# Reordering the per-tile software pipeline of the layer-1 edge loop on the scalar, tensor and vector engines, with the waits adjusted to match

A Trainium2 kernel in raw Bass, reviewed for correctness before it was run.

## The reference

~~~python
import numpy as np
import jax
import jax.numpy as jnp
def _softmax(x, axis=-1):
    return jax.nn.softmax(x, axis=axis)
def _gelu(x):
    return jax.nn.gelu(x, approximate=True)
def _silu(x):
    return jax.nn.silu(x)
def _sigmoid(x):
    return jax.nn.sigmoid(x)
def _layernorm(x, axis=-1, eps=1e-05):
    m = jnp.mean(x, axis=axis, keepdims=True)
    v = jnp.var(x, axis=axis, keepdims=True)
    return (x - m) / jnp.sqrt(v + eps)
def _scatter_add(tgt, idx, src, axis=0):
    return tgt.at[idx].add(src)
def _segment_sum(src, seg, n):
    return jax.ops.segment_sum(src, seg, n)
kernel_name = 'mk_gnn_resnorm_d2_gnn_r16_c14c93'
def setup_inputs(seed: int=0):
    np.random.seed(seed)
    _w = jnp.asarray
    def _rec_inputs():
        import jax
        import jax.numpy as jnp
        _gk = jax.random.key(seed)
        x = -0.0009044 + 1 * jax.random.normal(jax.random.fold_in(_gk, 1), (6250, 16), jnp.float32)
        src = jax.random.randint(jax.random.fold_in(_gk, 2), (200000,), 0, 6250, jnp.int32)
        dst = jnp.minimum((6250 * jax.random.uniform(jax.random.fold_in(_gk, 3), (200000,)) ** 2.0).astype(jnp.int32), 99999)
        _o = jnp.argsort(dst, stable=True)
        src = src[_o]
        dst = dst[_o]
        edge_attr_16 = -3.57403e-05 + 0.999761 * jax.random.normal(jax.random.fold_in(_gk, 12), (200000, 16), jnp.float32)
        edge_attr_8 = -5.3897e-05 + 0.999841 * jax.random.normal(jax.random.fold_in(_gk, 13), (200000, 8), jnp.float32)
        node_vec1 = -0.00472126 + 0.997171 * jax.random.normal(jax.random.fold_in(_gk, 15), (6250, 1), jnp.float32)
        return (x, src, dst, edge_attr_16, edge_attr_8, node_vec1)
    x, src, dst, edge_attr_16, edge_attr_8, node_vec1 = _rec_inputs()
    def _L0_gnn_setup():
        import jax, jax.numpy as jnp
        import numpy as np
        N_NODES = 6250
        N_EDGES = 200000
        D_NODE = 16
        D_EDGE = 8
        D_HIDDEN = 16
        key = jax.random.key(seed)
        ks = jax.random.split(key, 8)
        node_features = jax.random.normal(ks[0], (N_NODES, D_NODE), dtype=jnp.float32)
        edge_attr_e3nn = jax.random.normal(ks[1], (N_EDGES, D_EDGE), dtype=jnp.float32)
        node_attr_scalar_raw = jax.random.normal(ks[2], (N_NODES, 1), dtype=jnp.float32)
        W_msg_tp = jax.random.normal(ks[3], (D_NODE, D_EDGE, D_HIDDEN), dtype=jnp.float32)
        W_msg_lin = jax.random.normal(ks[4], (D_HIDDEN, D_HIDDEN), dtype=jnp.float32)
        W_upd_tp = jax.random.normal(ks[5], (D_NODE, D_HIDDEN, D_HIDDEN), dtype=jnp.float32)
        W_upd_lin = jax.random.normal(ks[6], (D_HIDDEN, D_NODE), dtype=jnp.float32)
        edge_index = jax.random.randint(ks[7], (2, N_EDGES), 0, N_NODES, dtype=jnp.int64)
        return {'node_features': node_features, 'edge_attr_e3nn': edge_attr_e3nn, 'node_attr_scalar_raw': node_attr_scalar_raw, 'W_msg_tp': W_msg_tp, 'W_msg_lin': W_msg_lin, 'W_upd_tp': W_upd_tp, 'W_upd_lin': W_upd_lin, 'edge_index': edge_index}
    _L0_gnn_all = _L0_gnn_setup()
    _L0_gnn_in = {k: v for k, v in _L0_gnn_all.items() if k in ('W_msg_tp', 'W_msg_lin', 'W_upd_tp', 'W_upd_lin')}
    del _L0_gnn_all
    def _L1_gnn_setup():
        import jax, jax.numpy as jnp
        import numpy as np
        N_NODES = 1875
        N_EDGES = 18750
        IN_FEATS = 16
        OUT_FEATS = 16
        EDGE_DIM = 16
        key = jax.random.key(seed)
        ks = jax.random.split(key, 8)
        feat = jax.random.normal(ks[0], (N_NODES, IN_FEATS), dtype=jnp.float32)
        efeat = jax.random.normal(ks[1], (N_EDGES, EDGE_DIM), dtype=jnp.float32)
        W_msg = jax.random.normal(ks[2], (EDGE_DIM, IN_FEATS * OUT_FEATS), dtype=jnp.float32) * 0.1
        b_msg = jnp.zeros((IN_FEATS * OUT_FEATS,), dtype=jnp.float32)
        W_attn = jax.random.normal(ks[3], (EDGE_DIM, IN_FEATS * OUT_FEATS), dtype=jnp.float32) * 0.1
        b_attn = jnp.zeros((IN_FEATS * OUT_FEATS,), dtype=jnp.float32)
        src = jax.random.randint(ks[4], (N_EDGES,), 0, N_NODES, dtype=jnp.int32)
        dst = jax.random.randint(ks[5], (N_EDGES,), 0, N_NODES, dtype=jnp.int32)
        return {'feat': feat, 'efeat': efeat, 'W_msg': W_msg, 'b_msg': b_msg, 'W_attn': W_attn, 'b_attn': b_attn, 'src': src, 'dst': dst}
    _L1_gnn_all = _L1_gnn_setup()
    _L1_gnn_in = {k: v for k, v in _L1_gnn_all.items() if k in ('W_msg', 'b_msg', 'W_attn', 'b_attn')}
    del _L1_gnn_all
    return {'x': x, 'src': src, 'dst': dst, 'edge_attr_16': edge_attr_16, 'edge_attr_8': edge_attr_8, 'node_vec1': node_vec1, 'L0_gnn_W_msg_tp': _L0_gnn_in['W_msg_tp'], 'L0_gnn_W_msg_lin': _L0_gnn_in['W_msg_lin'], 'L0_gnn_W_upd_tp': _L0_gnn_in['W_upd_tp'], 'L0_gnn_W_upd_lin': _L0_gnn_in['W_upd_lin'], 'L1_gnn_W_msg': _L1_gnn_in['W_msg'], 'L1_gnn_b_msg': _L1_gnn_in['b_msg'], 'L1_gnn_W_attn': _L1_gnn_in['W_attn'], 'L1_gnn_b_attn': _L1_gnn_in['b_attn']}
def reference(x, src, dst, edge_attr_16, edge_attr_8, node_vec1, L0_gnn_W_msg_tp, L0_gnn_W_msg_lin, L0_gnn_W_upd_tp, L0_gnn_W_upd_lin, L1_gnn_W_msg, L1_gnn_b_msg, L1_gnn_W_attn, L1_gnn_b_attn):
    import jax
    import jax.numpy as jnp
    def _L0_gnn_ref(node_features, edge_attr_e3nn, node_attr_scalar_raw, W_msg_tp, W_msg_lin, W_upd_tp, W_upd_lin, edge_index):
        import jax, jax.numpy as jnp
        import numpy as np
        N_NODES = 6250
        N_EDGES = 200000
        D_NODE = 16
        D_EDGE = 8
        D_HIDDEN = 16
        n_nodes = node_features.shape[0]
        row = edge_index[0]
        col = edge_index[1]
        norm_msg_tp = 1.0 / np.float32(np.sqrt(D_NODE * D_EDGE))
        norm_upd_tp = 1.0 / np.float32(np.sqrt(D_NODE * D_HIDDEN))
        norm_lin = 1.0 / np.float32(np.sqrt(D_HIDDEN))
        x_j = node_features[col]
        m = jnp.einsum('ei,ej,ijh->eh', x_j, edge_attr_e3nn, W_msg_tp) * norm_msg_tp
        m = jax.nn.silu(m)
        m = m @ W_msg_lin * norm_lin
        agg = jax.ops.segment_sum(m, row, num_segments=n_nodes)
        u = jnp.einsum('ni,nh,ihk->nk', node_features, agg, W_upd_tp) * norm_upd_tp
        u = jax.nn.silu(u)
        u = u @ W_upd_lin * norm_lin
        return node_features + u
    def _L1_gnn_ref(feat, efeat, W_msg, b_msg, W_attn, b_attn, src, dst):
        import jax, jax.numpy as jnp
        import numpy as np
        N_NODES = 1875
        N_EDGES = 18750
        IN_FEATS = 16
        OUT_FEATS = 16
        EDGE_DIM = 16
        N, in_f = feat.shape
        E = efeat.shape[0]
        w_m = (efeat @ W_msg + b_msg).reshape(E, in_f, -1)
        w_a = (efeat @ W_attn + b_attn).reshape(E, in_f, -1)
        h_src = feat[src][:, :, None]
        e1 = w_m * h_src
        e2 = w_a * h_src
        seg_max = jax.ops.segment_max(e2, dst, num_segments=N)
        ex = jnp.exp(e2 - seg_max[dst])
        denom = jax.ops.segment_sum(ex, dst, num_segments=N)
        attn = ex / denom[dst]
        ft = jax.ops.segment_sum(e1 * attn, dst, num_segments=N)
        return ft.sum(axis=1)
    edge_index = jnp.stack([src, dst])
    x = _layernorm(x + _L0_gnn_ref(x, edge_attr_8, node_vec1, L0_gnn_W_msg_tp, L0_gnn_W_msg_lin, L0_gnn_W_upd_tp, L0_gnn_W_upd_lin, edge_index), axis=-1)
    x = _layernorm(x + _L1_gnn_ref(x, edge_attr_16, L1_gnn_W_msg, L1_gnn_b_msg, L1_gnn_W_attn, L1_gnn_b_attn, src, dst), axis=-1)
    return x
_drawn_inputs = setup_inputs
def setup_inputs(seed=0):
    import zlib
    import numpy as np
    out = dict(_drawn_inputs(seed))
    spreads = {'L1_gnn_b_msg': (0.0, 0.1), 'L1_gnn_b_attn': (0.0, 0.1)}
    factors = {}
    for name, (base, spread) in spreads.items():
        noise = np.random.default_rng([zlib.crc32(name.encode()), seed]).standard_normal(out[name].shape)
        drawn = base * np.exp(spread * noise) if base else spread * noise
        out[name] = jnp.asarray(drawn.astype(out[name].dtype))
    for name, factor in factors.items():
        out[name] = (out[name] * factor).astype(out[name].dtype)
    return out
~~~

## The kernel before

This version passed the check below.

Parts that the change does not touch are left out, as marked.

~~~python
from contextlib import ExitStack
import concourse.bass as bass
from concourse import mybir
F32 = mybir.dt.float32
F16 = mybir.dt.float16
BF16 = mybir.dt.bfloat16
I32 = mybir.dt.int32
ALU = mybir.AluOpType
ACT = mybir.ActivationFunctionType
AX = mybir.AxisListType.X
N = 6250
E = 200000
D = 16
DE = 8
P = 125
CH = E // P
J = 8
LANES = 128
B4 = 4
ROW8, ROW16 = 1000, 2000
WORDS = 3
LO = 8
HI = -(-N // LO)
NB = -(-HI // 128)
NG = NB * LO
NPAD = NB * 128 * LO
HIP = NB * 128
C = D * D
BIG = 1.0e38
SMP = 8
SBL = CH // SMP
PL = 128
TN = -(-N // PL)
RN = 10
NEAR = 5
GP = 128
G4 = 4
NTB = 5
NT = 214
GT = 2 * NT
U = 8
MW = 15
KS = 99
EW = 51
HI3, MID2, LOW1, ONE1 = 0, 3 * D, 5 * D, 6 * D
EMPTY, NEUTRAL = GP * GT, GP * GT + 1
ROWS = GP * GT + 2
SKIP = ROWS
assert GP * GT * G4 >= E + (G4 - 1) * N and J == 2 * G4
EPS = 1e-5
FULL = N // (128 * LO)
REST = (N - FULL * 128 * LO) // LO
LAST = N - FULL * 128 * LO - REST * LO
CUT = 512
SAMPLE_STEP = 9
SEARCHES = (TN + 1) // RN
assert SEARCHES * RN == TN + 1 and PL * TN >= N and CH % SMP == 0
BLOCK_STEP = SAMPLE_STEP + 2
TOTAL_STEP = BLOCK_STEP + TN + 1 + 7
PAY_STEP = TOTAL_STEP + 6
FILL_STEP = PAY_STEP + 5
OVER_STEP = FILL_STEP + 2
KEY_STEP = OVER_STEP + 1 + 4 + 4 + 1 + 2 + 2
GROUP_STEPS = KEY_STEP + 6
def gnn(nc, x, src, dst, ea16, ea8, node_vec1, Wmt, Wml, Wut, Wul, Wm, bm, Wa, ba, out):
    ctx = ExitStack()
    with ctx:
        def sb(name, shape, dt=F32):
            return ctx.enter_context(nc.sbuf_tensor(name, shape, dt))
        def sem(name):
            return ctx.enter_context(nc.semaphore(name))
        btab = nc.dram_tensor("btab", (NPAD, DE * D), F32, kind="Internal").ap()
        x1tab = nc.dram_tensor("x1tab", (NPAD, D), F32, kind="Internal").ap()
        smax = nc.dram_tensor("smax", (ROWS, C), F32, kind="Internal").ap()
        ssum = nc.dram_tensor("ssum", (ROWS, 2 * C), F32, kind="Internal").ap()
        lasttab = nc.dram_tensor("lasttab", (NPAD,), I32, kind="Internal").ap()
        stab = nc.dram_tensor("stab", (G4 + E + G4, WORDS), I32, kind="Internal").ap()
        tab8 = nc.dram_tensor("tab8", (G4 + E + G4, DE), F32, kind="Internal").ap()
        tab16 = nc.dram_tensor("tab16", (G4 + E + G4, D), F32, kind="Internal").ap()
        etab = nc.dram_tensor("etab", (GP, NT, J * EW), I32, kind="Internal").ap()
        meta1 = nc.dram_tensor("meta1", (GP, NT, MW), I32, kind="Internal").ap()
        gtab = nc.dram_tensor("gtab", (GP * GT, 4), F32, kind="Internal").ap()
# ... lines 83 to 128 left out
        def gsb(name, shape, dt=F32):
            return groups.enter_context(nc.sbuf_tensor(name, shape, dt))
# ... lines 131 to 147 left out
        pg = groups.enter_context(nc.psum_tensor("pg", [128, 2, CUT], F32))
# ... lines 149 to 156 left out
        with ExitStack() as st:
            def tsb(name, shape, dt=F32):
                return st.enter_context(nc.sbuf_tensor(name, shape, dt))
# ... lines 160 to 198 left out
            pt = st.enter_context(nc.psum_tensor("pt", [128, 2, CUT], F32))
            pb = st.enter_context(nc.psum_tensor("pb", [128, 2, 2, CUT], F32))
            block = st.enter_context(nc.Block())
            @block.sync
            def _(sp):
                sp.dma_start(smpi[:, :], dst.rearrange("(p a e) -> p a e", p=P, a=SMP)[:, :, 0], allow_slow_non_contiguous=True).then_inc(sample_in, 16)
                sp.dma_start(srci[:, :], src.rearrange("(p e) -> p e", p=P)).then_inc(index_in, 16)
                sp.wait_ge(consts_made, 12)
# ... lines 207 to 256 left out
            def _(g):
# ... lines 258 to 287 left out
                for n in range(TN):
                    g.indirect_dma_start(gtab, bass.IndirectOffsetOnAxis(ap=gidx[:, n:n + 1], axis=0), pay[:, n, :], None,
                                         bounds_check=GP * GT - 1, oob_is_err=False).then_inc(gtab_out, 16)
            @block.vector
            def _(v):
# ... lines 293 to 384 left out
            def _(pe):
# ... lines 386 to 408 left out
                pe.wait_ge(g_step, TOTAL_STEP)
                pe.matmul(pg[:, 1, 0:1], tri[0:PL, :], ngf[:, 2, TN - 1:TN], start=True, stop=True).then_inc(g_pe, 1)
            @block.scalar
            def _(act):
                act.wait_ge(index_in, 16)
                act.copy(words[:, :, 2], srci[:, :]).then_inc(src_put, 1)
                act.wait_ge(inputs_in, 16 * (5 + 2 * LO + 4))
                act.copy(w0t[:, :].rearrange("i (h j) -> i h j", h=D),
                         w0[0:D, :].rearrange("i (j h) -> i h j", j=DE)).then_inc(w0_turned, 1)
                for s in range(NG // 4):
                    act.wait_ge(xt_made, s + 1)
                    act.copy(xt[0:D, 4 * s:4 * s + 4, :].rearrange("c g n -> c (g n)"), pt[0:D, s % 2, :]).then_inc(xt_copied, 1)
                for s in range(NG // 4):
                    act.wait_ge(b_made, s + 1)
# ... lines 423 to 431 left out
        with ExitStack() as st:
            def tsb(name, shape, dt=F32):
                return st.enter_context(nc.sbuf_tensor(name, shape, dt))
# ... lines 435 to 455 left out
            pagg = st.enter_context(nc.psum_tensor("pagg", [128, 2, CUT], F32))
# ... lines 457 to 484 left out
            G = J // G4
# ... lines 486 to 497 left out
            def _(sp):
# ... lines 499 to 534 left out
                for c in range(B4):
                    sp.wait_ge(join_out[c], 16 + 16 * ((NT + 3 - c) // B4))
                sp.wait_ge(table_cleared, 64)
            @block.gpsimd
# ... lines 539 to 566 left out
            def _(v):
                v.memset(zb[:, :], 0.0).then_inc(zeroed, 1)
                for h in range(B4):
                    v.memset(split(h, ONE1, 2 * (EW - 1)), 1.0).then_inc(ones_made, 1)
                v.sem_inc(used, 2)
                def group_words():
# ... lines 573 to 691 left out
            def _(act):
# ... lines 693 to 699 left out
                def one_tile(k, c, t):
                    h = c % 2
                    act.wait_ge(join_out[c], 16 * (t + 1))
                    act.wait_ge(words_in[c], 16 * (t + 1))
                    act.copy(joined[:, c, :, EW - 1], hl[:, c, :, 2]).then_inc(src_kept, 1)
                    act.wait_ge(features_in[c], 16 * (t + 1))
                    act.copy(split(c, HI3, MID2).rearrange("p j (a c) -> p j a c", a=3),
                             e16[:, c, :, :].unsqueeze(2).to_broadcast([LANES, J, 3, D])).then_inc(high_split, 1)
                    act.wait_ge(ohl_done, k + 1)
                    act.copy(ohx[:, h, :, :, :], ohl[:, h, :, :].unsqueeze(3).to_broadcast([LANES, J, LO, D])).then_inc(ohx_done, 1)
                    act.wait_ge(msg_done, k + 1)
                    act.activation(sact[:, h, :, :], msg[:, h, :, :], ACT.Silu, scale=float((D * DE) ** -0.5)).then_inc(act_done, 1)
                    act.activation(s1[:, h, :, :], msg[:, h, :, :], ACT.Silu, scale=float((D * DE) ** -0.5)).then_inc(act_done, 1)
                    middle(k, c)
                with act.Fori(0, NT // B4) as t:
# ... lines 715 to 719 left out
            def _(pe):
# ... lines 721 to 727 left out
                pe.wait_ge(g_step, KEY_STEP)
                pe.matmul(pg[:, 0, 0:1], shift[:, :], ends[:, 4:5], start=True, stop=True).then_inc(g_pe, 1)
                def one_tile(k, c, t):
                    h = c % 2
                    pe.wait_ge(stt_done, 3 * k + 3)
                    pe.wait_ge(ohh_done, J * k + J)
                    for i in range(J):
                        for a in range(3):
                            w = stt[:, h, a, i, :, :].rearrange("p l c -> p (l c)")
                            pe.matmul(pagg[:, 0, :], w, ohh[:, h, i, 0:CUT], start=False, stop=False, skip_group_check=True)
                            ins = pe.matmul(pagg[:, 1, 0:HI - CUT], w, ohh[:, h, i, CUT:HI], start=False, stop=False,
                                            skip_group_check=True)
                    ins.then_inc(used, 1)
                steps(pe, one_tile)
                pe.matmul(pagg[:, 0, :], zb[:, 0:128], zb[:, :], start=False, stop=True, skip_group_check=True)
                pe.matmul(pagg[:, 1, 0:HI - CUT], zb[:, 0:128], zb[:, 0:HI - CUT], start=False, stop=True,
                          skip_group_check=True).then_inc(summed, 1)
        groups.close()
        def layer_norm(v, step, base):
# ... lines 747 to 766 left out
        with ExitStack() as st:
            def tsb(name, shape, dt=F32):
                return st.enter_context(nc.sbuf_tensor(name, shape, dt))
# ... lines 770 to 774 left out
            pa = st.enter_context(nc.psum_tensor("pa", [128, 2, CUT], F32))
            pc = st.enter_context(nc.psum_tensor("pc", [128, 2, CUT], F32))
            pu = st.enter_context(nc.psum_tensor("pu", [128, 2, CUT], F32))
            pv = st.enter_context(nc.psum_tensor("pv", [128, 2, CUT], F32))
# ... lines 779 to 793 left out
            def _(pe):
                for b in range(NB):
                    ins = pe.matmul(bank(pa, b), aggt[:, b * 128:(b + 1) * 128], wlin[:, :], start=True, stop=True)
                ins.then_inc(agg_made, 1)
                for s in range(NG // 2):
                    if s >= 2:
                        pe.wait_ge(prod_done, s - 1)
                    for r in range(2):
                        ins = pe.matmul(pc[:, s % 2, r * C:(r + 1) * C], xt[:, 2 * s + r, :], wu[0:D, :], start=True, stop=True)
                    ins.then_inc(c_made, 1)
                pe.wait_ge(us_done, 1)
# ... lines 805 to 808 left out
                for b in range(NB):
                    ins = pe.matmul(bank(pv, b), ut[:, b, :], wul[:, :], start=True, stop=True)
                ins.then_inc(v_made, 1)
            @block.vector
# ... lines 813 to 842 left out
            def _(act):
                act.wait_ge(u_done, NG // 2)
                act.activation(us[:, :, :, :], u[:, :, :, :], ACT.Silu, scale=float((D * D) ** -0.5)).then_inc(us_done, 1)
                act.wait_ge(n_step, 8)
                act.activation(stat[:, 2, :], stat[:, 1, :], ACT.Sqrt).then_inc(n_root, 1)
# ... lines 848 to 853 left out
        with ExitStack() as st:
            def tsb(name, shape, dt=F32):
                return st.enter_context(nc.sbuf_tensor(name, shape, dt))
            mt = tsb("mt1", [GP, U, MW], I32)
            edge = tsb("edge", [GP, U, J, EW], I32)
            xg = tsb("xg", [GP, 4, J, D])
            et = tsb("et", [KS, 2, J, 128], BF16)
            work = tsb("work", [GP, 4, J, D, 2, D])
            state = tsb("state", [GP, 4, 6 * C])
            top = tsb("top1", [GP, 7, C])
            nident = tsb("nident", [128, 128])
            corr = tsb("corr", [GP, 4, C])
            pt = st.enter_context(nc.psum_tensor("pt1", [128, J, 128], BF16))
            gap = st.enter_context(nc.psum_tensor("gap", [128, C], F32))
            pw = st.enter_context(nc.psum_tensor("pw", [128, 4, CUT], F32))
            ps = st.enter_context(nc.psum_tensor("ps", [128, 2, CUT], F32))
            tile_in = [sem(f"l1_tile_in{q}") for q in range(U)]
            x_in = [sem(f"l1_x_in{q}") for q in range(4)]
            stored = [sem(f"l1_stored{q}") for q in range(4)]
            primed = sem("l1_primed")
            ps_zeroed = sem("l1_ps_zeroed")
            turned = sem("l1_turned")
            et_copied = sem("l1_et_copied")
            w_made = sem("l1_w_made")
            w_used = sem("l1_w_used")
            fourth_used = sem("l1_fourth_used")
            masked = sem("l1_masked")
            chain = sem("l1_chain")
            gap_done = sem("l1_gap_done")
            less = sem("l1_less")
            corr_done = sem("l1_corr_done")
            exped = sem("l1_exped")
            p_done = sem("l1_p_done")
            carried = sem("l1_carried")
            a_summed = sem("l1_a_summed")
            b_filled = sem("l1_b_filled")
            a_copied = sem("l1_a_copied")
            b_summed = sem("l1_b_summed")
            b_copied_out = sem("l1_b_copied_out")
            block = st.enter_context(nc.Block())
            H = J // 2
            MS = 5
            FIRST_NEG, SECOND_NEG, KEEP, MASKS, FORGET = 1, 2, 3, 4, 12
            def tile(t, q, off):
                m = q + off
                if isinstance(t, int) and not 0 <= U * t + m < NT:
                    return None
                return U * t + m, m % U, t + m // U
            def channels(t, a=None):
                return t.rearrange("p (i o) -> p i o", i=D) if a is None else t.rearrange("p (i a o) -> p i a o", i=D, a=a)
            def wait(eng, what, value):
                if not isinstance(value, int) or value > 0:
                    eng.wait_ge(what, value)
            def rounds(eng, body, before, after):
                for n in range(-before, U):
                    body(n // U, n % U)
                with eng.Fori(1, NT // U) as t:
                    for q in range(U):
                        body(t, q)
                for n in range(NT // U * U, NT + after):
                    body(n // U, n % U)
            def word(b, i):
                return mt[:, b, i:i + 1].bitcast(F32)
            @block.sync
            def _(sp):
                def load(n, q):
                    sp.dma_start(edge[:, q, :, :].rearrange("p j c -> p (j c)"),
                                 etab.rearrange("p t c -> p (t c)")[:, bass.ds(n * J * EW, J * EW)]).then_inc(tile_in[q], 16)
                    sp.dma_start(mt[:, q, :], meta1.rearrange("p t c -> p (t c)")[:, bass.ds(n * MW, MW)]).then_inc(tile_in[q], 16)
                def load_after(n, q):
                    sp.wait_ge(b_filled, n + 1)
                    sp.nop(nofuse=True)
                    load(n + U, q)
                def store(n, q):
                    sp.wait_ge(b_copied_out, n + 1)
                    sp.nop(nofuse=True)
                    sp.dma_start(ssum[0:GP * GT, :].rearrange("(p t) c -> p (t c)", p=GP)[:, bass.ds(n * 4 * C, 4 * C)],
                                 state[:, q % 4, 2 * C:6 * C]).then_inc(stored[q % 4], 16)
                    sp.dma_start(smax[0:GP * GT, :].rearrange("(p t) c -> p (t c)", p=GP)[:, bass.ds(n * 2 * C, 2 * C)],
                                 state[:, q % 4, 0:2 * C]).then_inc(stored[q % 4], 16)
                for q in range(U):
                    load(q, q)
                with sp.Fori(0, NT // U - 1) as t:
                    for q in range(U):
                        load_after(U * t + q, q)
                        store(U * t + q, q)
                for n in range(NT // U * U - U, NT):
                    if n + U < NT:
                        load_after(n, n % U)
                    store(n, n % U)
                for q in range(4):
                    sp.wait_ge(stored[q], 32 * ((NT + 3 - q) // 4))
            @block.gpsimd
            def _(g):
                g.memset(state[:, 3, :], 0.0).then_inc(primed, 1)
                g.wait_ge(primed, 1)
                def body(t, q):
                    if at := tile(t, q, 3):
                        n, b, r = at
                        g.wait_ge(tile_in[b], 32 * (r + 1))
                        wait(g, w_used, 2 + H * (n - 3) if not isinstance(n, int) or n >= 4 else 0)
                        wait(g, fourth_used, n - 3)
                        g.nop(nofuse=True)
                        for i in range(J):
                            g.indirect_dma_start(xg[:, b % 4, i, :], None, x1tab,
                                                 bass.IndirectOffsetOnAxis(ap=edge[:, b, i, EW - 1:EW], axis=0)).then_inc(x_in[b % 4], 16)
                rounds(g, body, 3, 0)
            @block.scalar
            def _(act):
                act.wait_ge(primed, 1)
                act.wait_ge(ps_zeroed, 1)
                def mask_slots(at, lo, hi):
                    n, b, r = at
                    for i in range(lo, hi):
                        if i % 2 == 0:
                            act.wait_ge(w_used, 2 + H * n + i // 2 + 1)
                        if i == 3:
                            act.wait_ge(fourth_used, n + 1)
                        s = work[:, b % 4, i, :, 0, :]
                        act.activation(s, s, ACT.Identity, bias=word(b, MASKS + i)).then_inc(masked, 1)
                def body(t, q):
                    last, now, ahead = tile(t, q, -1), tile(t, q, 0), tile(t, q, 1)
                    if ahead:
                        n, b, r = ahead
                        wait(act, b_summed, n - 3)
                        act.wait_ge(w_made, J * n + 4)
                        act.wait_ge(x_in[b % 4], 16 * J * (2 * r + b // 4 + 1))
                        for c in range(D):
                            ins = act.activation(work[:, b % 4, 3, c, :, :].rearrange("p a o -> p (a o)"), pw[:, 3, 2 * D * c:2 * D * (c + 1)],
                                                 ACT.Identity, scale=xg[:, b % 4, 3, c:c + 1])
                        ins.then_inc(fourth_used, 1)
                    if last:
                        n, b, r = last
                        act.wait_ge(a_summed, n + 1)
                        wait(act, b_copied_out, n)
                        act.activation(ps[:, 1, :], ps[:, 0, :], ACT.Identity, scale=word(b, KEEP)).then_inc(b_filled, 1)
                        act.copy(state[:, b % 4, 2 * C:4 * C], ps[:, 0, :]).then_inc(a_copied, 1)
                    if at := tile(t, q, 2):
                        n, b, r = at
                        act.wait_ge(turned, n + 1)
                        wait(act, w_made, J * (n - 1))
                        act.copy(et[:, b % 2, :, :], pt[0:KS, :, :]).then_inc(et_copied, 1)
                    if ahead:
                        mask_slots(ahead, 0, 2)
                    if now:
                        n, b, r = now
                        for half in (1, 0):
                            act.wait_ge(less, 2 * n + 2 - half)
                            s = work[:, b % 4, half * H:(half + 1) * H, :, 0, :]
                            act.activation(s, s, ACT.Exp).then_inc(exped, 1)
                        act.wait_ge(gap_done, n + 1)
                        act.activation(corr[:, b % 4, :], gap[:, :], ACT.Exp, bias=word(b, FORGET)).then_inc(corr_done, 1)
                    if ahead:
                        mask_slots(ahead, 2, J)
                    if last:
                        n, b, r = last
                        if isinstance(n, int) and n == NT - 1:
                            act.wait_ge(b_summed, n + 1)
                        else:
                            act.wait_ge(carried, n + 2)
                        act.copy(state[:, b % 4, 4 * C:6 * C], ps[:, 1, :]).then_inc(b_copied_out, 1)
                rounds(act, body, 2, 1)
            @block.tensor
            def _(pe):
                pe.wait_ge(primed, 1)
                for h in range(2):
                    ins = pe.matmul(ps[:, h, :], ident[:, :], state[:, 3, 2 * C:4 * C], start=True, stop=True)
                ins.then_inc(ps_zeroed, 1)
                def body(t, q):
                    def weigh(at, i):
                        n, b, r = at
                        if i % 2 == 0:
                            wait(pe, w_used, H * n + i // 2 + 1)
                        if i == 7:
                            pe.wait_ge(fourth_used, n + 1)
                        pe.matmul(pw[:, i % 4, :], et[:, b % 2, i, :], w99[:, :],
                                  start=True, stop=True).then_inc(w_made, 1)
                    def total(at, i):
                        n, b, r = at
                        return pe.matmul(ps[:, i // G4, :], ident[:, :], work[:, b % 4, i, :, :, :].rearrange("p i a o -> p (i a o)"),
                                         start=False, stop=i % G4 == G4 - 1, skip_group_check=True)
                    done, now, ahead, next_but_one = tile(t, q, -1), tile(t, q, 0), tile(t, q, 1), tile(t, q, 2)
                    if now:
                        n, b, r = now
                        wait(pe, carried, n)
                        wait(pe, corr_done, n)
                        wait(pe, chain, MS * (n - 1) + 4)
                        pe.matmul(gap[:, :], ident[:, :], state[:, (b - 1) % 4, C:2 * C], start=True, stop=False)
                    if done:
                        n, b, r = done
                        pe.wait_ge(carried, n + 1)
                        for i in range(G4):
                            if i % 2 == 0:
                                pe.wait_ge(p_done, H * n + i // 2 + 1)
                            ins = total(done, i)
                        ins.then_inc(a_summed, 1)
                    if next_but_one:
                        n, b, r = next_but_one
                        pe.wait_ge(tile_in[b], 32 * (r + 1))
                        wait(pe, et_copied, n)
                        for i in range(J):
                            ins = pe.transpose(pt[0:KS, i, :], edge[:, b, i, 0:EW - 1].bitcast(BF16)[:, 0:KS], identb[:, :])
                        ins.then_inc(turned, 1)
                    if ahead:
                        weigh(ahead, 4)
                        weigh(ahead, 5)
                    if now:
                        n, b, r = now
                        pe.wait_ge(chain, MS * n + 5)
                        pe.matmul(gap[:, :], nident[:, :], state[:, b % 4, 0:C], start=False, stop=True).then_inc(gap_done, 1)
                    if done:
                        n, b, r = done
                        pe.wait_ge(p_done, H * (n + 1))
                        pe.wait_ge(b_filled, n + 1)
                        total(done, 4)
                        total(done, 5)
                    if ahead:
                        weigh(ahead, 6)
                        weigh(ahead, 7)
                    if done:
                        total(done, 6)
                        total(done, 7).then_inc(b_summed, 1)
                    if next_but_one:
                        pe.wait_ge(et_copied, next_but_one[0] + 1)
                        for i in range(4):
                            weigh(next_but_one, i)
                rounds(pe, body, 2, 1)
            @block.vector
            def _(v):
                v.sem_inc(w_used, 2)
                v.tensor_scalar(nident[:, :], ident[:, :], -1.0, None, ALU.mult)
                v.wait_ge(primed, 1)
                v.wait_ge(ps_zeroed, 1)
                def edges(at, i):
                    n, b, r = at
                    v.wait_ge(w_made, J * n + i + 2)
                    k = 1 if i == 2 else 2
                    v.tensor_tensor(work[:, b % 4, i:i + k, :, :, :].rearrange("p j i a o -> p (j i) (a o)"),
                                    pw[:, i % 4:i % 4 + k, :].rearrange("p j (i c) -> p (j i) c", i=D),
                                    xg[:, b % 4, i:i + k, :].rearrange("p j i -> p (j i)").unsqueeze(2).to_broadcast([GP, k * D, 2 * D]),
                                    ALU.mult).then_inc(w_used, 1)
                def first_maxima(at):
                    n, b, r = at
                    s = work[:, b % 4, :, :, 0, :]
                    out = lambda lo, hi: top[:, lo:hi, :].rearrange("p j (i o) -> p j i o", i=D)
                    v.wait_ge(masked, J * n + G4)
                    v.tensor_tensor(out(0, 2), s[:, 0:2], s[:, 2:4], ALU.max)
                    v.wait_ge(masked, J * n + J)
                    v.tensor_tensor(out(2, 4), s[:, 4:6], s[:, 6:8], ALU.max).then_inc(chain, 1)
                def second_maxima(at):
                    n, b, r = at
                    both = top[:, 0:4, :].rearrange("p (g s) c -> p g s c", g=2)
                    v.wait_ge(chain, MS * n + 1)
                    v.tensor_tensor(top[:, 4:6, :], both[:, :, 0, :], both[:, :, 1, :], ALU.max).then_inc(chain, 1)
                def with_old(at):
                    n, b, r = at
                    v.wait_ge(chain, MS * n + 2)
                    v.scalar_tensor_tensor(out=top[:, 6, :], in0=state[:, (b - 1) % 4, C:2 * C], scalar=word(b, FIRST_NEG),
                                           in1=top[:, 4, :], op0=ALU.add, op1=ALU.max).then_inc(chain, 1)
                def most_of_second(at):
                    n, b, r = at
                    wait(v, stored[b % 4], 32 * (2 * r + b // 4))
                    v.wait_ge(chain, MS * n + 3)
                    v.scalar_tensor_tensor(out=state[:, b % 4, C:2 * C], in0=top[:, 6, :], scalar=word(b, SECOND_NEG),
                                           in1=top[:, 5, :], op0=ALU.add, op1=ALU.max).then_inc(chain, 1)
                def most_of_first(at):
                    n, b, r = at
                    v.wait_ge(chain, MS * n + 4)
                    v.scalar_tensor_tensor(out=state[:, b % 4, 0:C], in0=state[:, b % 4, C:2 * C], scalar=word(b, SECOND_NEG),
                                           in1=top[:, 6, :], op0=ALU.add, op1=ALU.max).then_inc(chain, 1)
                def less_most(at, half):
                    n, b, r = at
                    v.wait_ge(chain, MS * n + (5 if half == 0 else 4))
                    s = work[:, b % 4, half * H:(half + 1) * H, :, 0, :]
                    v.tensor_tensor(s, s, channels(state[:, b % 4, half * C:(half + 1) * C]).unsqueeze(1).to_broadcast([GP, H, D, D]),
                                    ALU.subtract).then_inc(less, 1)
                def products(at, half):
                    n, b, r = at
                    v.wait_ge(exped, 2 * n + 2 - half)
                    w = work[:, b % 4, half * H:(half + 1) * H, :, :, :]
                    v.tensor_tensor(w[:, :, :, 1, :], w[:, :, :, 1, :], w[:, :, :, 0, :], ALU.mult).then_inc(p_done, 2)
                def carry_on(at):
                    n, b, r = at
                    v.wait_ge(corr_done, n + 1)
                    wait(v, b_summed, n)
                    wait(v, a_copied, n)
                    v.tensor_tensor(channels(ps[:, 0, :], 2), channels(ps[:, 1, :], 2),
                                    channels(corr[:, b % 4, :]).unsqueeze(2).to_broadcast([GP, D, 2, D]),
                                    ALU.mult).then_inc(carried, 1)
                def body(t, q):
                    last, now, ahead = tile(t, q, -1), tile(t, q, 0), tile(t, q, 1)
                    if now:
                        second_maxima(now)
                    if ahead:
                        v.wait_ge(x_in[ahead[1] % 4], 16 * J * (2 * ahead[2] + ahead[1] // 4 + 1))
                        edges(ahead, 0)
                    if now:
                        with_old(now)
                    if ahead:
                        edges(ahead, 2)
                    if now:
                        most_of_second(now)
                    if last:
                        products(last, 1)
                    if now:
                        most_of_first(now)
                        less_most(now, 1)
                        less_most(now, 0)
                    if ahead:
                        edges(ahead, 4)
                        edges(ahead, 6)
                    if now:
                        carry_on(now)
                        products(now, 0)
                    if ahead:
                        first_maxima(ahead)
                rounds(v, body, 1, 1)
        with ExitStack() as st:
            def tsb(name, shape, dt=F32):
                return st.enter_context(nc.sbuf_tensor(name, shape, dt))
            ht = tsb("ht", [GP, 2, 3 * C])
            both = tsb("both", [GP, 2, 2 * C])
            cs = tsb("cs", [128, 2, 4, GP, 2])
            kd = tsb("kd", [GP, 2, GP])
            kr = tsb("kr", [128, GP, 2])
            neg = tsb("neg", [128, 2 * GP])
            top = tsb("top", [128, 4, 2 * GP])
            dec = tsb("dec", [128, 4, 2 * GP])
            wgt = tsb("wgt", [128, 4, 2 * GP])
            run = tsb("run", [128, 4, 2 * GP])
            rowf = tsb("rowf", [GP, 4])
            nodex = tsb("nodex", [GP, 2], I32)
            nodeo = tsb("nodeo", [GP, 2], I32)
            xm = tsb("xm", [GP, 2, D])
            minv = tsb("minv", [GP, 2, D, D])
            mft = tsb("mft", [GP, 2, D])
            mstat = tsb("mstat", [GP, 3, 2])
            ym = tsb("ym", [GP, 2, D])
            ymc = tsb("ymc", [GP, 2, D])
            tab = tsb("tab", [128, NTB, LO * D, 2, D])
            ft = tsb("ft", [128, NB, LO, D])
            inv = tsb("inv", [128, 2, LO * D, D])
            least = tsb("least", [128, 1])
            pm = st.enter_context(nc.psum_tensor("pm", [128, 5, 4, 128], F32))
            tail_in = sem("merge_tail_in")
            head_in = sem("merge_head_in")
            xm_in = sem("merge_xm_in")
            nodes_made = sem("merge_nodes_made")
            least_made = sem("least_made")
            turned = sem("merge_turned")
            m_beside = sem("merge_m_beside")
            LAST_STEP = 22
# ... lines 1206 to 1219 left out
            FS = 7
# ... lines 1221 to 1223 left out
            def part(s, a, f):
                c = slice(f * 128, (f + 1) * 128)
                return both[:, s, c] if a == 0 else ht[:, s, C:3 * C][:, c]
            msum = ht[:, :, C:3 * C].rearrange("p s (i a o) -> p s i a o", i=D, a=2)
            @block.sync
# ... lines 1229 to 1241 left out
            def _(g):
# ... lines 1243 to 1259 left out
                for s in range(2):
                    g.indirect_dma_start(out, bass.IndirectOffsetOnAxis(ap=nodeo[:, s:s + 1], axis=0), ym[:, s, :], None,
                                         bounds_check=N - 1, oob_is_err=False).then_inc(m_out, 16)
                g.wait_ge(m_out, 32)
            @block.tensor
            def _(pe):
# ... lines 1266 to 1275 left out
                for s in range(2):
                    ins = pe.matmul(pm[:, 4, s, :], ones[:, :], kd[:, s, :], start=True, stop=True)
                ins.then_inc(turned, 1)
                pe.wait_ge(step, LAST_STEP)
                n = 0
# ... lines 1281 to 1286 left out
            def _(v):
                def sums_of_heads_and_tails():
# ... lines 1289 to 1301 left out
                    for s in range(2):
                        v.tensor_copy(both[:, s, :].rearrange("p (i a o) -> p i a o", i=D, a=2),
                                      ht[:, s, 0:C].rearrange("p (i o) -> p i o", i=D).unsqueeze(2).to_broadcast([GP, D, 2, D])).then_inc(m_beside, 1)
                    v.wait_ge(turned, 1)
                    n = 0
                    for a in range(2):
# ... lines 1308 to 1413 left out
            def _(act):
                def guess(b):
# ... lines 1416 to 1419 left out
                    act.wait_ge(logged, b + 1)
                    act.activation(inv[:, b % 2, :, :], inv[:, b % 2, :, :], ACT.Exp, scale=-1.0).then_inc(guessed, 1)
                act.wait_ge(least_made, 1)
                guess(0)
# ... lines 1424 to 1430 left out
                act.wait_ge(m_logged, 1)
                act.activation(minv[:, :, :, :], minv[:, :, :, :], ACT.Exp, scale=-1.0).then_inc(m_guessed, 1)
                guess(3)
                act.wait_ge(m_step, 11)
# ... lines 1435 to 1439 left out
_INS = ['x', 'src', 'dst', 'edge_attr_16', 'edge_attr_8', 'node_vec1', 'L0_gnn_W_msg_tp', 'L0_gnn_W_msg_lin',
        'L0_gnn_W_upd_tp', 'L0_gnn_W_upd_lin', 'L1_gnn_W_msg', 'L1_gnn_b_msg', 'L1_gnn_W_attn', 'L1_gnn_b_attn']
_OUTS = [((N, D), 'float32')]
def kernel(**inputs):
# ... lines 1444 to 1449 left out
    for name in _INS:
        a = _np.ascontiguousarray(inputs[name])
        arrays[f"in_{name}_dram"] = a
        args.append(nc.dram_tensor(f"in_{name}_dram", a.shape, _mybir.dt.from_np(a.dtype), kind="ExternalInput").ap())
    for i, (shape, dtype) in enumerate(_OUTS):
        dt = _mybir.dt.from_np(_np.dtype(dtype))
        args.append(nc.dram_tensor(f"out_{i}_dram", shape, dt, kind="ExternalOutput").ap())
# ... lines 1457 to 1460 left out
~~~

## The change

The layer-1 loop keeps several tiles in flight, and this change shifts work within each trip so that engines stall less on one another. The tensor engine transposes the tile two ahead first and closes the `gap` group later. The scalar engine does the `et` copy and the first masks before it fills the second running sum. The vector engine runs `products(now, 0)` and `first_maxima(ahead)` before `carry_on(now)`, and the scalar copy of the second sum now waits directly for the matmuls that complete it.

~~~diff
--- before.py
+++ after.py
@@ -981,21 +981,23 @@
                         for c in range(D):
                             ins = act.activation(work[:, b % 4, 3, c, :, :].rearrange("p a o -> p (a o)"), pw[:, 3, 2 * D * c:2 * D * (c + 1)],
                                                  ACT.Identity, scale=xg[:, b % 4, 3, c:c + 1])
                         ins.then_inc(fourth_used, 1)
-                    if last:
-                        n, b, r = last
-                        act.wait_ge(a_summed, n + 1)
-                        wait(act, b_copied_out, n)
-                        act.activation(ps[:, 1, :], ps[:, 0, :], ACT.Identity, scale=word(b, KEEP)).then_inc(b_filled, 1)
-                        act.copy(state[:, b % 4, 2 * C:4 * C], ps[:, 0, :]).then_inc(a_copied, 1)
                     if at := tile(t, q, 2):
                         n, b, r = at
                         act.wait_ge(turned, n + 1)
                         wait(act, w_made, J * (n - 1))
                         act.copy(et[:, b % 2, :, :], pt[0:KS, :, :]).then_inc(et_copied, 1)
                     if ahead:
                         mask_slots(ahead, 0, 2)
+                    if last:
+                        n, b, r = last
+                        act.wait_ge(a_summed, n + 1)
+                        wait(act, b_copied_out, n)
+                        act.activation(ps[:, 1, :], ps[:, 0, :], ACT.Identity, scale=word(b, KEEP)).then_inc(b_filled, 1)
+                        act.copy(state[:, b % 4, 2 * C:4 * C], ps[:, 0, :]).then_inc(a_copied, 1)
+                    if ahead:
+                        mask_slots(ahead, 2, H)
                     if now:
                         n, b, r = now
                         for half in (1, 0):
                             act.wait_ge(less, 2 * n + 2 - half)
@@ -1003,15 +1005,12 @@
                             act.activation(s, s, ACT.Exp).then_inc(exped, 1)
                         act.wait_ge(gap_done, n + 1)
                         act.activation(corr[:, b % 4, :], gap[:, :], ACT.Exp, bias=word(b, FORGET)).then_inc(corr_done, 1)
                     if ahead:
-                        mask_slots(ahead, 2, J)
+                        mask_slots(ahead, H, J)
                     if last:
                         n, b, r = last
-                        if isinstance(n, int) and n == NT - 1:
-                            act.wait_ge(b_summed, n + 1)
-                        else:
-                            act.wait_ge(carried, n + 2)
+                        act.wait_ge(b_summed, n + 1)
                         act.copy(state[:, b % 4, 4 * C:6 * C], ps[:, 1, :]).then_inc(b_copied_out, 1)
                 rounds(act, body, 2, 1)
             @block.tensor
             def _(pe):
@@ -1032,11 +1031,17 @@
                         n, b, r = at
                         return pe.matmul(ps[:, i // G4, :], ident[:, :], work[:, b % 4, i, :, :, :].rearrange("p i a o -> p (i a o)"),
                                          start=False, stop=i % G4 == G4 - 1, skip_group_check=True)
                     done, now, ahead, next_but_one = tile(t, q, -1), tile(t, q, 0), tile(t, q, 1), tile(t, q, 2)
+                    if next_but_one:
+                        n, b, r = next_but_one
+                        pe.wait_ge(tile_in[b], 32 * (r + 1))
+                        wait(pe, et_copied, n)
+                        for i in range(J):
+                            ins = pe.transpose(pt[0:KS, i, :], edge[:, b, i, 0:EW - 1].bitcast(BF16)[:, 0:KS], identb[:, :])
+                        ins.then_inc(turned, 1)
                     if now:
                         n, b, r = now
-                        wait(pe, carried, n)
                         wait(pe, corr_done, n)
                         wait(pe, chain, MS * (n - 1) + 4)
                         pe.matmul(gap[:, :], ident[:, :], state[:, (b - 1) % 4, C:2 * C], start=True, stop=False)
                     if done:
@@ -1046,28 +1051,21 @@
                             if i % 2 == 0:
                                 pe.wait_ge(p_done, H * n + i // 2 + 1)
                             ins = total(done, i)
                         ins.then_inc(a_summed, 1)
-                    if next_but_one:
-                        n, b, r = next_but_one
-                        pe.wait_ge(tile_in[b], 32 * (r + 1))
-                        wait(pe, et_copied, n)
-                        for i in range(J):
-                            ins = pe.transpose(pt[0:KS, i, :], edge[:, b, i, 0:EW - 1].bitcast(BF16)[:, 0:KS], identb[:, :])
-                        ins.then_inc(turned, 1)
                     if ahead:
                         weigh(ahead, 4)
                         weigh(ahead, 5)
-                    if now:
-                        n, b, r = now
-                        pe.wait_ge(chain, MS * n + 5)
-                        pe.matmul(gap[:, :], nident[:, :], state[:, b % 4, 0:C], start=False, stop=True).then_inc(gap_done, 1)
                     if done:
                         n, b, r = done
                         pe.wait_ge(p_done, H * (n + 1))
                         pe.wait_ge(b_filled, n + 1)
                         total(done, 4)
                         total(done, 5)
+                    if now:
+                        n, b, r = now
+                        pe.wait_ge(chain, MS * n + 5)
+                        pe.matmul(gap[:, :], nident[:, :], state[:, b % 4, 0:C], start=False, stop=True).then_inc(gap_done, 1)
                     if ahead:
                         weigh(ahead, 6)
                         weigh(ahead, 7)
                     if done:
@@ -1162,12 +1160,13 @@
                     if ahead:
                         edges(ahead, 4)
                         edges(ahead, 6)
                     if now:
-                        carry_on(now)
                         products(now, 0)
                     if ahead:
                         first_maxima(ahead)
+                    if now:
+                        carry_on(now)
                 rounds(v, body, 1, 1)
         with ExitStack() as st:
             def tsb(name, shape, dt=F32):
                 return st.enter_context(nc.sbuf_tensor(name, shape, dt))
~~~

## The check

The check is the build for the chip, then a run in the instruction-level simulator with its race detector on. The run must end, and the outputs must be finite and agree with the reference within bounds. The ways it can end:

A. it passes
B. a data race: two accesses to the same memory (SBUF, PSUM or DRAM) that nothing orders, a PSUM bank conflict among them
C. a semaphore race: a wait that different increments can meet, or an increment or clear that is not ordered with a wait and can change what the wait sees
D. deadlock or hang: instructions wait on each other for ever, whether the build finds the cycle, the simulator stops, or the run times out
E. NaN or inf turns up in an output or on the way
F. wrong values: finite, but they differ from the reference by more than the check allows
G. a read of memory that was never written or still holds another tile's data, or an access out of bounds
H. the build refuses the kernel: no space, an operand or instruction that the hardware rules do not allow, or a check of the builder such as low-precision accumulation
I. the chip stops the program with an error

## The review, before the run

Notation: trip k has now = k, last/done = k-1, ahead = k+1 and next_but_one = k+2. Trips run from -2 (vector: -1) to 214, with NT = 214.

**Deadlock.** The cross-engine waits inside trip k were followed in the new order.
- The scalar fill of `ps[:, 1, :]` needs `a_summed` k. That needs `carried` k and `p_done` 4(k-1)+2, both from vector trip k-1.
- PE totals 4 and 5 need `b_filled` k and the `products(k-1, 1)` of vector trip k, which needs only `exped` from trip k-1.
- The closing `gap` matmul now sits behind those totals and needs chain 5k+5. The scalar exponent of `gap` comes after the fill in scalar order, so no cycle forms.
- `edges(k+1, 6)` needs weighs 6 and 7, which follow that `gap` matmul. The last masks need those edges, `first_maxima(k+1)` needs the masks, and `carry_on(k)` comes last. Nothing earlier in trip k waits for `carried` k+1.
- The prologue works: `v.sem_inc(w_used, 2)` covers weighs 0 to 3 of tile 0. The epilogue at trip 214 needs `b_summed` 214, which PE reaches.

**Counts.** Per tile, `chain` gains 5, `w_used` 4, `p_done` 4, `masked` 8 (split 2+2+4) and `w_made` 8. None changed. Each of these has a single incrementing engine.

**`pt` and `et`.** The early transposes still wait for `et_copied` k+2, so the previous copy out of `pt` is finished. The copy into `et[:, b % 2]` waits for `w_made` 8(k+1), which covers all weighs of tile k. Safe.

**`gap`.** The removed `wait(pe, carried, n)` did not guard it. `corr_done` k covers the scalar read, and chain 5(k-1)+4 covers the state operand. Safe.

**`work`, `xg`, `corr`, `state`, `mt`.**
- `work` is reused four tiles later. `b_summed` k-2 guards the scalar writer. The vector writer is guarded by `carry_on(k-1)`, still earlier in its program.
- `corr` and `state` are reused four tiles later, behind `carried` and `stored`.
- `load_after` still waits for `b_filled`, after every reader of those words.

**`ps[:, 0, :]`.** `carry_on(k)` writes it after `a_copied` k. PE adds after `carried`, and the scalar engine reads after `a_summed`. Safe.

**`ps[:, 1, :]`.** This bank deserves the least trust. `CUT` is 512 fp32, so `ps[:, 1, :]` is exactly one 2 KiB bank, and all 128 partitions are used. It has two readers on different engines:
- the scalar `act.copy(state[:, b % 4, 4 * C:6 * C], ps[:, 1, :])`;
- the vector `carry_on(k)`, whose first input is `channels(ps[:, 1, :], 2)`.

The old code ordered them with `act.wait_ge(carried, n + 2)`: the copy of tile n began only after `carry_on(n+1)`. It fell back to `b_summed` only for tile NT-1, which has no later carry. The new code uses `b_summed, n + 1` for every tile.

With n = k-1, the copy waits for `b_summed` k. `carry_on(k)` waits for `corr_done` k+1, `b_summed` k and `a_copied` k. It does not wait for `b_copied_out`. All three of its semaphores can be met before the copy begins, because `a_copied` and `corr_done` come earlier in the scalar body.

Placing `carry_on` after `first_maxima(ahead)` does not help. The last wait there is `masked` 8(k+1)+8, and those masks immediately precede the copy on the scalar queue. By rough timing the copy may finish while the second maximum runs, but no semaphore ensures it.

No data can change, since both accesses are reads and the next writer (`b_filled` of tile k) is ordered after both. But the Trainium skill's PSUM page counts two engines reading one bank and quadrant at the same time as a collision. The outcome depends on whether the detector treats an unordered read pair as a bank conflict. The old special case suggests that this pair had to be kept apart.

**Numerics, shapes, build.** The arithmetic, operands and accumulation order are unchanged. `H` is defined before its new uses.

Chances: A 0.33, B 0.59, C 0.02, D 0.03, E 0.005, F 0.01, G 0.005, H 0.005, I 0.005.

Forecast: B

## The result

The version failed with a data race.

~~~text
PsumBankConflict: PSUM bank conflict (core 0): DVE READ(ps) and the earlier Activation READ(ps) both use PSUM bank 7, partitions 0-31, and nothing orders them: the earlier instruction is Activation instruction #1403 and engine DVE is only synchronized with Activation instructions through #1402. Two engines may not access one 2048-byte PSUM bank within the same 32-partition quadrant at the same time, reads included and whether or not their bytes overlap (here partitions 0-127 on Activation and 0-127 on DVE): the bank is one single-ported RAM per partition and the hardware does not arbitrate. On trn2 the NEFF runs to completion and NRT reports TRAINIUM_NC_ERROR_TYPE_PSUM_COLLISION (NRT_EXEC_COMPLETED_WITH_ERR, code 1004), a colliding read can return corrupted data and a colliding Activation or DVE write is mostly dropped; measured for every pairing of a PE write, an Activation read or write and a DVE read or write in one block, clean across quadrants and across banks. Order the two with a semaphore wait, or put them on different banks. (neuron-cc's scheduler fences such pairs, in a pass concourse does not run; Tile serializes the accesses to each PSUM bank.)
Prior Instruction I-3802 : ACT TensorCopy wait:S[l1_b_summed]>=1 out=[dt.float32@state_set+1024:[[6144, 128], [1, 512]]] in=[dt.float32@ps_set+512:[[1024, 128], [1, 512]]]  update:S[l1_b_copied_out]++1
Current Instruction I-6114 : DVE TensorTensor wait:S[l1_a_copied]>=1 out=[dt.float32@ps_set:[[1024, 128], [1, 512]]] in=[dt.float32@ps_set+512:[[1024, 128], [1, 512]], dt.float32@corr_set+256:[[1024, 128], [16, 16], [0, 2], [1, 16]]] op=AluOpType.mult  update:S[l1_carried]++1
Prior Instruction Traceback:
  File
~~~

## The repair

A later version passed the same check. Against the failing version:

~~~diff
--- before.py
+++ after.py
@@ -1127,19 +1127,19 @@
                                     ALU.subtract).then_inc(less, 1)
                 def products(at, half):
                     n, b, r = at
                     v.wait_ge(exped, 2 * n + 2 - half)
                     w = work[:, b % 4, half * H:(half + 1) * H, :, :, :]
                     v.tensor_tensor(w[:, :, :, 1, :], w[:, :, :, 1, :], w[:, :, :, 0, :], ALU.mult).then_inc(p_done, 2)
                 def carry_on(at):
                     n, b, r = at
                     v.wait_ge(corr_done, n + 1)
-                    wait(v, b_summed, n)
+                    wait(v, b_copied_out, n)
                     wait(v, a_copied, n)
                     v.tensor_tensor(channels(ps[:, 0, :], 2), channels(ps[:, 1, :], 2),
                                     channels(corr[:, b % 4, :]).unsqueeze(2).to_broadcast([GP, D, 2, D]),
                                     ALU.mult).then_inc(carried, 1)
                 def body(t, q):
                     last, now, ahead = tile(t, q, -1), tile(t, q, 0), tile(t, q, 1)
                     if now:
                         second_maxima(now)
                     if ahead:
~~~

## Why

**The two accesses.** The scalar engine's `act.copy(state[:, b % 4, 4 * C:6 * C], ps[:, 1, :])` and the vector engine's `carry_on` both read all 512 fp32 columns of `ps[:, 1, :]` on 128 partitions. The message places that slice in PSUM bank 7.

**Which tiles.** The copy in the message waits for `l1_b_summed` >= 1. With `act.wait_ge(b_summed, n + 1)` that is n = 0, and its output offset 1024 = 4 * C is slot 0 of `state`. The vector instruction waits for `l1_a_copied` >= 1 and reads `corr_set+256`, which is slot 1, so it is `carry_on` with n = 1. Both belong to trip 1: the copy handles `last` = 0 and the vector engine handles `now` = 1. This is the first trip in which such a pair can exist, because `carry_on` for tile 0 has no earlier copy beside it.

**Why nothing orders them.** In trip 1 the copy waits only for `b_summed` 1. `carry_on(1)` waits for `corr_done` 2, `b_summed` 1 and `a_copied` 1. The scalar engine raises the second `corr_done` and the first `a_copied` earlier in its own body, and `b_summed` comes from the tensor engine. None of these shows that the copy has finished.

The vector engine's latest tie to the scalar engine is in `first_maxima(ahead)`, which waits for `masked` J*2 + J = 24. The activation that meets this wait is the last of `mask_slots(ahead, H, J)`, directly in front of the copy. That fits the message: the copy is Activation instruction #1403, and DVE is synchronized only through #1402.

**What the change removed.** The old copy waited with `act.wait_ge(carried, n + 2)`, that is, until `carry_on` of tile n + 1 was done. Only tile NT - 1 used `b_summed`, because `carried` never passes 214. The change applied the `b_summed` wait to every tile and put no edge in the other direction. Tiles 0 to 212 each have a following `carry_on`, so the loop holds 213 unordered pairs. The run shown reports one.

**The repair.** One line differs: in `carry_on`, `wait(v, b_summed, n)` becomes `wait(v, b_copied_out, n)`. Now `carry_on` of tile n starts only after the copies of tiles 0 to n - 1 have completed. The edge runs opposite to the old one, from copy to `carry_on`.

The dropped `b_summed` wait is still implied, since the copy of tile n - 1 itself waits for `b_summed` n. No cycle arises. That copy needs the masks of tile n + 1 and the totals of tile n - 1. These need vector work placed before `carry_on(n)`, and no later `carried` count.

This is a real ordering by semaphore and does not merely silence the check. The version with it passed.

**Lines that have nothing to do with it.** These all remain in the passing version:
- the earlier transposes and the later closing `gap` matmul;
- the removed `wait(pe, carried, n)`;
- the moved scalar fill and the split masks;
- the move of `carry_on` behind `first_maxima(ahead)`.

Restoring the old `carried, n + 2` wait with its special case should also order the pair in the new arrangement (not run).

**Not settled.** The message reports missing order. It does not show that the two reads overlapped in time, nor how often they would on a chip.

## On a chip

Yes, whenever the two reads overlap. The Trainium skill's PSUM page and the tool message both say that a ScalarE read and a VectorE read of one bank and quadrant collide, that the run ends with status 1004, and that colliding reads can return wrong data. By the code, such data would go into the stored sums in `ssum` or into the running sum carried on in `ps[:, 0, :]`; no chip run is shown.

## The review in hindsight

The review named the cause and forecast B. The deciding step was to list what each reader of `ps[:, 1, :]` waits for: "It does not wait for `b_copied_out`. All three of its semaphores can be met before the copy begins". It then tested whether the new place of `carry_on` supplied the missing edge, and found that the last mask only "immediately precede[s] the copy on the scalar queue". The message says the same with #1402 and #1403. The repair's `b_copied_out` wait is the one the review found missing.

One statement is wrong: "No data can change, since both accesses are reads". The PSUM page says that colliding readers mostly get wrong data, reads against reads included. Both results are used, one stored to `ssum` and the other carried into the next tile's sum. This understated the harm and made the outcome seem to depend only on "whether the detector treats an unordered read pair as a bank conflict", although the review had just cited the rule that makes such a pair a collision. It also left A at 0.33, which was too generous.

## What to carry to other kernels

When a wait is loosened or replaced, list every other engine that touches the same PSUM bank and quadrant, readers included, and find a semaphore edge in one direction or the other for each pair. On PSUM, two reads of one bank and quadrant by different engines need ordering just as a write and a read do. A wait on a neighbouring instruction does not cover the one behind it: here the vector engine was synchronized through the activation just before the copy, and that was one instruction short. When an edge between two such reads is removed so that an engine can run sooner, add the opposite edge and check that it closes no cycle.
